# A change to a kernel

A Trainium2 kernel in raw Bass. Each change is traced through the code before it is run; then its result is given, and at the end why.

## The inputs

From the reference program:

~~~python
kernel_name = 'mk_perceiver_d1_seqx_r8_58e566'
~~~

The reference program's inputs, by name, type and shape:

~~~text
x: float32 [32, 64, 256]
ctx_2048: float32 [32, 1601, 256]
L0_xattn_wq: float32 [256, 256]
L0_xattn_bq: float32 [256]
L0_xattn_wkv: float32 [512, 256]
L0_xattn_bkv: float32 [512]
L0_xattn_wp: float32 [256, 256]
L0_xattn_bp: float32 [256]
L0_attn_x_proj_w: float32 [160, 256]
L0_attn_dt_proj_w: float32 [256, 128]
L0_attn_dt_proj_b: float32 [256]
L0_attn_A_log: float32 [256, 16]
L0_attn_D_param: float32 [256]
L0_ffn_gate_w: float32 [64, 256]
L0_ffn_w_gate: float32 [64, 96, 256]
L0_ffn_w_up: float32 [64, 96, 256]
L0_ffn_w_down: float32 [64, 256, 96]
~~~

## The kernel

This version passes the check below. Parts that the changes do not touch are left out, as marked.

~~~python
from contextlib import ExitStack
import numpy as np
import concourse.bass as bass
from concourse import mybir
F32 = mybir.dt.float32
F32R = mybir.dt.float32r
BF16 = mybir.dt.bfloat16
U32 = mybir.dt.uint32
ALU = mybir.AluOpType
ACT = mybir.ActivationFunctionType
AX = mybir.AxisListType
P = 128
B, N, D = 32, 64, 256
# ... lines 14 to 16 left out
TOK = B * N
PAIRS = TOK // P
HG = 8
STRIPS = 4
KT = (M + P - 1) // P
NS, R = 16, 128
E, TOPK, FF = 64, 8, 96
CAP = 2 * TOK * TOPK // E
CT = CAP // P
# ... lines 26 to 28 left out
SLOTS = STEPS * STRIPS
V_UNITS = [[2 * u, 2 * u + 1] for u in range(KT // 2 - 1)] + [[KT - 1], [KT - 3, KT - 2]]
BANKS = 3
WIDTHS = [4, 3, 3, 3]
# ... lines 33 to 36 left out
XW = D + 2 * TOPK
NO_PLACE = TOK * TOPK
# ... lines 39 to 56 left out
def group(n, k):
    first = sum(WIDTHS[(n + 1 + j) % STRIPS] for j in range(k))
    return range(first, first + WIDTHS[(n + 1 + k) % STRIPS])
# ... lines 60 to 68 left out
def small_at(G, place):
# ... lines 70 to 72 left out
    for name in MIX.get((slot, place), []):
# ... lines 74 to 122 left out
def after(eng, sem, value):
    if isinstance(value, int) and value <= 0:
        return
    eng.wait_ge(sem, value)
class Chain:
    def __init__(self, eng, sem, turn, per, pause=None):
        self.eng, self.sem, self.base, self.per, self.n, self.pause = eng, sem, turn * per, per, 0, pause
    def __call__(self, ins):
        self.n += 1
        ins.then_inc(self.sem, 1)
        self.eng.wait_ge(self.sem, self.base + self.n)
    def carried(self, ins=None):
# ... lines 135 to 137 left out
        self.eng.memset(self.pause, 0.0).then_inc(self.sem, 1)
    def end(self):
        assert self.n == self.per, self.n
def mixer_phase(nc, io, dram):
    with ExitStack() as ctx:
        def sb(name, shape, dt=F32):
            return ctx.enter_context(nc.sbuf_tensor("sb_" + name, shape, dt))
        def sem(name):
            return ctx.enter_context(nc.semaphore(name))
# ... lines 147 to 149 left out
        ctx_t = [sb(f"ctx{n}", [P, DT, MC]) for n in range(2)]
        xpT = sb("xpT", [P, DT, R + 2 * NS])
        dpT = sb("dpT", [P, D])
        gateT = sb("gateT", [P, DT, E])
# ... lines 154 to 159 left out
        ident = sb("ident", [P, P])
        headmask = sb("headmask", [P, 2])
        before = sb("before", [P, P], BF16)
        ones = sb("ones", [P, P], BF16)
        iota_e = sb("iota_e", [P, E])
# ... lines 165 to 204 left out
        row3 = sb("row3", [P, XW])
        ln3 = row3[:, 0:D]
        tokid = sb("tokid", [P, TOPK])
        none = sb("none", [P, 4 * XW])
        ln3T = oqT
        pr = sb("pr", [P, E])
        pr2 = sb("pr2", [P, E])
        sel = sb("sel", [P, E], BF16)
        slotv = sb("slotv", [P, E])
        base_e = sb("base_e", [P, E])
        top = sb("top", [P, TOPK])
        topi = sb("topi", [P, TOPK], U32)
        topf = sb("topf", [P, 5, TOPK])
        junk = sb("junk", [P, TOPK, E])
        sc_idx = sb("sc_idx", [P, TOPK], U32)
        scores_all = dram["scores_sb"]
        S = ctx.enter_context(nc.psum_tensor("S", [P, 2048], F32))
        ring = [ctx.enter_context(nc.psum_tensor(f"W{n}", [P, 512], F32)) for n in range(BANKS)]
        O = ctx.enter_context(nc.psum_tensor("O", [P, 512], F32))
# ... lines 224 to 232 left out
        x_in = sem("x_in")
# ... lines 234 to 264 left out
        block = ctx.enter_context(nc.Block())
        wq_load = (wq_rows, io["wq"].rearrange("(k p) i -> p k i", p=P))
        kv_loads = (
            (wkv_in[:], io["wkvT"].rearrange("(k p) o -> p k o", p=P)),
            (q_cols[:], io["bq"]), (pair_cols[:], io["bk"]),
        )
        loads = (
            (wp_rows, io["wp"].rearrange("(k p) i -> p k i", p=P)),
            (xpT[:], io["xpT"].rearrange("(k p) o -> p k o", p=P)),
            (dpT[:], io["dpT"]),
            (gateT[:], io["gateT"].rearrange("(k p) o -> p k o", p=P)),
            (cols[:, 0, :], io["dtb"]), (cols[:, 1, :], io["Dp"]),
            (bv_row[:], io["bv"].partition_broadcast(P)),
            (bp_row[:], io["bp"].partition_broadcast(P)),
            (A[:], io["A_log"].rearrange("(h p) n -> p h n", p=P)),
# ... lines 280 to 286 left out
        def _(sp):
            def x_rows(i):
                return io["x"][bass.ds(i * P, P), :]
            def load_ctx(i, b):
                sp.dma_start(ctx_t[b][:], io["ctxT"][bass.ds(2 * i + b, 1)].rearrange("o (k p) m -> p (o k) m", p=P)).then_inc(ctx_in[b], 16)
            sp.dma_start(*wq_load).then_inc(wq_in, 16)
            sp.dma_start(x_q[:], x_rows(0)).then_inc(x_in, 16)
            for dst, src in kv_loads:
                sp.dma_start(dst, src).then_inc(kv_in, 16)
            load_ctx(0, 0)
            for dst, src in loads:
                sp.dma_start(dst, src).then_inc(w_in, 16)
            load_ctx(0, 1)
            def deal_queries(pair, half):
                sp.wait_ge(q_up, pair + 1)
                after(sp, s_done, pair * SLOTS - SLOTS // 2 * (1 - half))
# ... lines 303 to 306 left out
            def clear(n):
                rows = E * CAP // CLEARS
                sp.dma_start(dram["xe"][n * rows:(n + 1) * rows, :].rearrange("(a p c) d -> p a (c d)", p=P, c=4),
                             none[:].unsqueeze(1).to_broadcast([P, rows // (4 * P), 4 * XW])).then_inc(xe_clear, 16)
            def clear_y(n):
                rows = TOK * TOPK // Y_CLEARS
                sp.dma_start(dram["y"][n * rows:(n + 1) * rows, :].rearrange("(a p c) d -> p a (c d)", p=P, c=4),
# ... lines 314 to 316 left out
            for G in range(END):
# ... lines 318 to 328 left out
                if slot == 0 and nxt:
                    sp.wait_ge(ring_full, full_at("XQ", i))
                    sp.dma_start(x_q[:], x_rows(i + 1)).then_inc(x_in, 16)
                if slot == 3 and 1 <= i <= PAIRS:
                    after(sp, dve_up, dve_at(i - 2, "X2"))
# ... lines 334 to 337 left out
                if m == 2 and p is not None:
                    sp.wait_ge(ring_free["dve"], free_at("xp", p))
                    sp.dma_start(dram["bc"], BCT[:]).then_inc(bc_out, 16)
                    sp.wait_ge(bc_out, 16 * (p + 1))
                    for part, landed in enumerate((b_in, c_in)):
                        own = slice(part * NS, (part + 1) * NS)
                        sp.dma_start(BC[:, own, :].rearrange("p n t -> p (n t)"),
                                     dram["bc"][own, :].rearrange("n t -> (n t)").partition_broadcast(P)).then_inc(landed, 16)
                if m == 13 and p is not None:
                    sp.wait_ge(dve_up, dve_at(p, "LN3"))
                    sp.dma_start(dram["x3"][bass.ds(p * P, P), :], x3[:]).then_inc(x3_out, 16)
# ... lines 349 to 351 left out
        def _(pool):
            pool.memset(ident[:], 0.0).then_inc(consts, 1)
# ... lines 354 to 359 left out
            pool.iota(iota_e[:], [[1, E]], base=0, channel_multiplier=0,
                      allow_small_or_imprecise_dtypes=True).then_inc(consts, 1)
            pool.iota(base_e[:], [[CAP, E]], base=0, channel_multiplier=0,
                      allow_small_or_imprecise_dtypes=True).then_inc(consts, 1)
            pool.iota(tokid[:], [[1, TOPK]], base=-NO_PLACE, channel_multiplier=TOPK,
                      allow_small_or_imprecise_dtypes=True).then_inc(consts, 1)
            pool.wait_ge(consts, 9)
            pool.affine_select(out=ident[:], in_=ident[:], compare_op=ALU.not_equal, fill=1.0, base=0,
# ... lines 368 to 379 left out
            def part_q(i):
                pool.wait_ge(q_f_up, i + 1)
                for half in range(2):
                    after(pool, q_in[half], 16 * 2 * QUADS * i)
# ... lines 384 to 389 left out
                pool.tensor_tensor(q_lo[:], q_own[:], q_hi[:].bitcast(F32), ALU.subtract).then_inc(q_up, 1)
# ... lines 391 to 400 left out
            def scatter(p, part):
                if p == 0 and part == 0:
                    pool.wait_ge(xe_clear, 16 * CLEARS)
                if part == 0:
                    pool.wait_ge(routed, p + 1)
                    pool.tensor_tensor(pause_p[:], neg_half[:], neg_half[:], ALU.add).then_inc(idx_seen, 1)
                    pool.wait_ge(idx_seen, p + 1)
                for t in range(part * TOPK // 4, (part + 1) * TOPK // 4):
                    pool.indirect_dma_start(
                        dram["xe"], bass.IndirectOffsetOnAxis(ap=sc_idx[:, t:t + 1], axis=0),
                        row3[:], None, bounds_check=E * CAP - 1, oob_is_err=False).then_inc(scattered, 16)
# ... lines 412 to 436 left out
            pool.wait_ge(scattered, 16 * TOPK * PAIRS)
        @block.tensor
        def _(pe):
# ... lines 440 to 445 left out
            def turn_w(rows, bank, parts):
                pe.wait_ge(wq_set, parts)
                for k in range(DT):
                    for o in range(DT):
                        ins = pe.transpose(bank[:, (k * DT + o) * P:(k * DT + o + 1) * P],
                                           rows[:, o, k * P:(k + 1) * P], ident[:])
                ins.then_inc(w_mm, 1)
            def turn_x(pair):
                W = take("XQ", pair)
                pe.wait_ge(lnq_up, pair + 1)
                for k in range(DT):
                    ins = pe.transpose(W[:, k * P:(k + 1) * P], lnq[:, k * P:(k + 1) * P], ident[:])
# ... lines 458 to 484 left out
            def scores(n):
# ... lines 486 to 489 left out
                after(pe, exp_done, n)
# ... lines 491 to 498 left out
            def turn(G, k):
                n = G - 1
                W = take("T", G, k)
                if k == 0:
                    pe.wait_ge(exp_done, n + 1)
                for at, t in enumerate(group(n, k)):
                    ins = pe.transpose(W[0:keys_in(t), at * P:(at + 1) * P],
                                       probs[n % 2][:, t * P:t * P + keys_in(t)], ident[:])
                ins.then_inc(ring_full, 1)
            def times_v(G):
                strips = in_flight(G)
                if G <= ALL_STRIPS:
# ... lines 511 to 513 left out
                    after(pe, ot_up, G - STRIPS)
# ... lines 515 to 525 left out
            def turn_o(step):
                W = take("O", step)
                pe.wait_ge(ot_up, (step + 1) * STRIPS)
                pe.transpose(W[:, 0:P], OT[step % 2][:], ident[:]).then_inc(ring_full, 1)
            def turn_two(p, name, src, ready, value):
                W = take(name, p)
                pe.wait_ge(ready, value)
                for k in range(DT):
                    ins = pe.transpose(W[:, k * P:(k + 1) * P], src(k), ident[:])
                ins.then_inc(ring_full, 1)
            def rest(name, p):
# ... lines 537 to 565 left out
                if name == "logits":
                    W = take("logits", p)
                    pe.wait_ge(ring_free["dve"], free_at("ln3T", p))
                    for k in range(DT):
                        ins = pe.matmul(W[:, 0:E], ln3T[:, k, :], gateT[:, k, :], start=(k == 0), stop=(k == DT - 1))
                    ins.then_inc(ring_full, 1)
                if name == "pos":
                    W = take("pos", p)
                    pe.wait_ge(dve_up, dve_at(p, "SEL"))
                    pe.matmul(W[:, 0:E], before[:], sel[:], start=True, stop=True)
                    pe.matmul(W[:, E:2 * E], ones[:], sel[:], start=True, stop=True).then_inc(ring_full, 1)
# ... lines 577 to 591 left out
            def small(G, place):
                for name, n in small_at(G, place):
# ... lines 594 to 601 left out
            for G in range(END):
                if G < ALL_STRIPS:
                    scores(G)
                if 0 < G <= ALL_STRIPS:
                    turn(G, 0)
                    turn(G, 1)
                if G % SLOTS in NO_VALUES:
                    if 0 < G <= ALL_STRIPS:
                        turn(G, 2)
                        turn(G, 3)
# ... lines 612 to 614 left out
                else:
# ... lines 616 to 618 left out
                    if 0 < G <= ALL_STRIPS:
                        turn(G, 2)
                        turn(G, 3)
# ... lines 622 to 628 left out
        def _(act):
            act.preload_act_table_set("natural_log_exp_and_others")
            def k_up(n):
                _, g, s = step_of(n)
                act.wait_ge(ring_full, full_at("K", n))
                after(act, s_done, n - STRIPS + 1)
                act.activation(K_hi[:, s, 0:CK], ring[bank_of("K", n)][:, 0:CK], ACT.Identity,
                               bias=pair_cols[:, g * STRIPS + s:g * STRIPS + s + 1]).then_inc(k_hi_up, 1)
            def turned(G, k):
                n = G - 1
                act.wait_ge(ring_full, full_at("T", G, k))
                after(act, pv_done, G - 1)
                wide = len(group(n, k)) * P
                act.activation(probsT[k][n % (k + 1)][:, 0:wide], ring[bank_of("T", G, k)][:, 0:wide], ACT.Copy)\
# ... lines 643 to 650 left out
            def ot_up_(n):
# ... lines 652 to 655 left out
                act.activation(OT[n // STRIPS % 2][32 * s:32 * s + 32, :], O[32 * s:32 * s + 32, 0:P], ACT.Copy).then_inc(ot_up, 1)
# ... lines 657 to 707 left out
        def _(dve):
# ... lines 709 to 715 left out
            def rounded(link, out, rows, s0):
                link(dve.tensor_scalar(out, rows, st[:, s0 + 1:s0 + 2], MAGIC, ALU.mult, ALU.add))
                link(dve.tensor_scalar(out, out, MAGIC, 127.0, ALU.subtract, ALU.min))
                return dve.tensor_scalar(out, out, -127.0, st[:, s0:s0 + 1], ALU.max, ALU.mult)
            def moments(link, x, s0, bn0):
                link.carried(dve.bn_stats(st[:, bn0:bn0 + 6], x))
                link(dve.bn_aggr(st[:, bn0 + 6:bn0 + 8], st[:, bn0:bn0 + 6]))
                return dve.tensor_scalar(st[:, s0:s0 + 1], st[:, bn0 + 7:bn0 + 8], EPS, None, ALU.add)
# ... lines 724 to 746 left out
            def moments_q(pair):
                link = Chain(dve, dve_q, pair, Q_LINKS, pause_q[:])
                dve.wait_ge(x_in, 16 * (pair + 1))
                moments(link, x_q[:], 0, 32).then_inc(var_up, 1)
                return link
            def norm_q(pair, link):
                dve.wait_ge(rstd_up, pair + 1)
                link(dve.tensor_scalar(lnq[:], x_q[:], st[:, 38:39], st[:, 1:2], ALU.subtract, ALU.mult))
# ... lines 755 to 760 left out
            def q_out(pair):
                dve.wait_ge(ring_full, full_at("Q", pair))
                after(dve, q_up, pair)
                for g in range(DT):
                    ins = dve.tensor_scalar(q_f[:, :, g, :], bank("Q", pair)[:, g * P:(g + 1) * P].rearrange("p (b n) -> p b n", b=2),
                                            q_cols[:, g:g + 1], DH ** -0.5, ALU.add, ALU.mult)
# ... lines 767 to 769 left out
            def k_low(n):
                _, g, s = step_of(n)
                dve.wait_ge(k_hi_up, n + 1)
                dve.scalar_tensor_tensor(K_lo[:, s, 0:CK], bank("K", n)[:, 0:CK],
                                         pair_cols[:, g * STRIPS + s:g * STRIPS + s + 1],
                                         K_hi[:, s, 0:CK].bitcast(F32), ALU.add, ALU.subtract).then_inc(ring_free["dve"], 1)
            def v_up(pair, b, unit):
                tiles = V_UNITS[unit]
                dve.wait_ge(ring_full, full_at("V", pair, b, unit))
                if pair > 0:
                    last = (pair - 1) * SLOTS + (b + 1) * 2 * STRIPS
                    dve.wait_ge(pv_done, max(multiplied_at(n, t) for n in range(last - STRIPS, last) for t in tiles))
# ... lines 782 to 803 left out
            def copy_out(name, p, dst):
                dve.wait_ge(ring_full, full_at(name, p))
                dve.tensor_copy(dst, bank(name, p)[:, 0:D]).then_inc(ring_free["dve"], 1)
            def scan_unit(p, unit, link):
# ... lines 808 to 813 left out
                dve.tensor_tensor_scan(flat, abar[q].rearrange("p n t -> p (n t)"), flat, 0.0,
                                       ALU.mult, ALU.add).then_inc(dve_up, 1)
# ... lines 816 to 819 left out
            def sum_unit(p, unit, link):
                h, q = divmod(unit, NS // QS)
                mine = bx[:, q * QS:(q + 1) * QS, :]
                link(dve.tensor_tensor(mine[:, 0:2, :], mine[:, 0:2, :], mine[:, 2:4, :], ALU.add))
                link(dve.tensor_tensor(mine[:, 0, :], mine[:, 0, :], mine[:, 1, :], ALU.add))
                if q == 0:
                    dve.scalar_tensor_tensor(y[:, h, :], ln2T[:, h, :], cols[:, DP, h:h + 1], mine[:, 0, :], ALU.mult, ALU.add)\
                       .then_inc(dve_y, 1)
                else:
                    dve.wait_ge(dve_y, p * UNITS + unit)
                    dve.tensor_tensor(y[:, h, :], y[:, h, :], mine[:, 0, :], ALU.add).then_inc(dve_y, 1)
            def up(ins):
                ins.then_inc(dve_up, 1)
            def rest_a(p, m, link):
                if m == 2:
                    copy_out("ln2T", p, ln2T[:].rearrange("p k t -> p (k t)"))
                if m == 3:
                    W = bank("dt", p)
                    dve.wait_ge(ring_full, full_at("dt", p))
                    link(dve.tensor_scalar(z[:, 0, :], W[:, 0:P], cols[:, DTB, 0:1], None, ALU.add))
                    dve.tensor_scalar(z[:, 1, :], W[:, P:2 * P], cols[:, DTB, 1:2], None, ALU.add).then_inc(ring_free["dve"], 1)
                    dve.wait_ge(ring_free["dve"], free_at("dt", p))
                    up(dve.scalar_tensor_tensor(negz, z[:], -1.0, z[:], ALU.mult, ALU.min))
                if m == 13:
                    after(dve, x3_out, 16 * p)
                    dve.wait_ge(ring_full, full_at("yT", p))
                    dve.tensor_tensor(x3[:], bank("yT", p)[:, 0:D], x2[:], ALU.add).then_inc(ring_free["dve"], 1)
# ... lines 847 to 858 left out
            def rest_b(p, m, link):
                if m == 0:
                    dve.wait_ge(ring_free["dve"], free_at("O", p * STEPS + 3))
                    link(dve.tensor_tensor(oq[:], o_tok[:], bv_row[:], ALU.add))
                    up(quantise(link, oq[:], oq[:], 4))
                if m == 1:
                    dve.wait_ge(xr_in, 16 * (p + 1))
                    link(dve.tensor_tensor(x_res[:], x_res[:], bp_row[:], ALU.add))
                    after(dve, x3_out, 16 * p)
                    dve.wait_ge(ring_full, full_at("proj", p))
                    dve.tensor_tensor(x2[:], bank("proj", p)[:, 0:D], x_res[:], ALU.add).then_inc(ring_free["dve"], 1)
# ... lines 870 to 874 left out
                    up(dve.tensor_scalar(st[:, 8:9], st[:, 47:48], EPS, None, ALU.add))
                    dve.wait_ge(pool_up, pool_at(p, "R2"))
                    up(dve.tensor_scalar(ln2[:], x2[:], st[:, 46:47], st[:, 9:10], ALU.subtract, ALU.mult))
                if m == 2:
                    after(dve, bc_out, 16 * p)
# ... lines 880 to 883 left out
                if m == 3:
                    dve.wait_ge(act_up, act_at(p, "EXPZ"))
                    up(dve.tensor_scalar(ez1, ez, 1.0, None, ALU.add))
                    dve.wait_ge(dve_up, dve_at(p, "EZ"))
                    link(dve.scalar_tensor_tensor(negz, ez1, 1.0, ez, ALU.subtract, ALU.subtract))
                    dve.wait_ge(act_up, act_at(p, "LNZ"))
                    link(dve.tensor_tensor(negz, lz, negz, ALU.subtract))
                    link(dve.scalar_tensor_tensor(dt_[:], z[:], 0.0, negz, ALU.max, ALU.add))
                    up(dve.tensor_tensor(u[:], dt_[:], ln2T[:], ALU.mult))
                if m == 13:
                    dve.wait_ge(pool_up, pool_at(p, "R3"))
                    after(dve, scattered, 16 * TOPK * p)
                    up(dve.tensor_scalar(ln3, x3[:], st[:, 54:55], st[:, 17:18], ALU.subtract, ALU.mult))
                if m == 14:
                    dve.wait_ge(ring_full, full_at("logits", p))
                    up(dve.tensor_reduce(st[:, 24:25], bank("logits", p)[:, 0:E], AX.X, ALU.max, negate=True))
                    dve.tensor_copy(pr2[:], bank("logits", p)[:, 0:E]).then_inc(ring_free["dve"], 1)
            def rest_c(p, m, link):
                if m == 15:
                    W = bank("pos", p)
                    dve.wait_ge(ring_full, full_at("pos", p))
                    link(dve.tensor_tensor(slotv[:], W[:, 0:E], base_e[:], ALU.add))
                    dve.tensor_tensor(base_e[:], W[:, E:2 * E], base_e[:], ALU.add).then_inc(ring_free["dve"], 1)
# ... lines 907 to 910 left out
            def route_begin(p):
                link = Chain(dve, dve_r, p, ROUTE_LINKS)
                link(dve.tensor_copy(idx, topi[:]))
                for t in range(TOPK):
# ... lines 915 to 917 left out
            def route_end(p, link):
                link(dve.scalar_tensor_tensor(pos, idx, -float(CAP), slot_, ALU.mult, ALU.add))
                link(dve.tensor_scalar(ok, pos, float(CAP), None, ALU.is_lt))
                link(dve.tensor_tensor(scores_all[:, bass.ds(p * TOPK, TOPK)], top[:], ok, ALU.mult))
                link(dve.tensor_scalar(row3[:, D:D + TOPK], idx, 1.0, None, ALU.add))
                link(dve.tensor_scalar(row3[:, D + TOPK:XW], tokid[:], float(p * P * TOPK), None, ALU.add))
                link(dve.tensor_scalar(out_, ok, -float(2 * E * CAP), float(2 * E * CAP), ALU.mult, ALU.add))
                dve.tensor_tensor(out_, out_, slot_, ALU.add).then_inc(dve_r, 1)
                dve.wait_ge(dve_r, p * ROUTE_LINKS + ROUTE_LINKS)
                after(dve, scattered, 16 * TOPK * p)
                dve.tensor_copy(sc_idx[:], out_).then_inc(routed, 1)
            q_link = moments_q(0)
            dve.wait_ge(wq_in, 16)
            for k in range(DT):
                round_w(wq_rows, k)
            norm_q(0, q_link)
            round_q(q_link)
            turned_wq()
            dve.wait_ge(kv_in, 16 * len(kv_loads))
            for name, n in START:
                if name == "K":
                    k_low(n)
                elif name == "XQ":
                    x_up(0)
                else:
                    q_out(0)
            dve.wait_ge(w_in, 16 * len(loads))
            for unit in range(len(V_UNITS)):
                v_up(0, 0, unit)
                if unit in (1, 3):
                    round_w(wp_rows, unit // 2)
            turned_wp()
            dve.wait_ge(wq_set, 4)
            dve.wait_ge(lowest, QUADS - 1)
            for G in range(END):
                i, slot = divmod(G, SLOTS)
                p, m = mixer_at(G)
                mix, nxt = p is not None, i + 1 < PAIRS
                v = values_at(G)
                for job in small_at(G, 0) if slot in FREED_FIRST else []:
                    if job[0] == "O":
                        norm_o(job[1])
                    if job[0] == "oqT":
                        copy_out("oqT", p, oqT[:].rearrange("p k t -> p (k t)"))
                if G < ALL_STRIPS:
                    strip_max(G)
                if m == 0:
                    link = Chain(dve, dve_b, p, B_LINKS, pause[:]) if mix else None
                for job in small_at(G, 0) if slot not in FREED_FIRST else []:
                    if job[0] == "O":
                        norm_o(job[1])
                if slot == 8 and nxt:
                    x_up(i + 1)
                if mix and m < 15:
                    rest_a(p, m, link)
                if v:
                    v_up(*v)
                if slot == 8 and i >= 2:
                    route_end(i - 2, route_link)
                if mix and m == 15:
                    rest_a(p, m, link)
                if mix:
                    rest_b(p, m, link)
                    if 0 <= m - FIRST_DECAY - 1 < UNITS:
                        scan_unit(p, m - FIRST_DECAY - 1, link)
                        if m - FIRST_DECAY - 1 not in SUMMED_LATE:
                            sum_unit(p, m - FIRST_DECAY - 1, link)
                if slot == 6 and i >= 2:
                    route_link = route_begin(i - 2)
                if G + STRIPS < ALL_STRIPS:
                    k_low(G + STRIPS)
                if slot == 8 and nxt:
                    q_out(i + 1)
                if mix:
                    if m - FIRST_DECAY - 1 in SUMMED_LATE:
                        sum_unit(p, m - FIRST_DECAY - 1, link)
                    rest_c(p, m, link)
                if slot == 1 and nxt:
                    q_link = moments_q(i + 1)
                if slot == 2 and nxt:
                    norm_q(i + 1, q_link)
                if slot == 4 and nxt:
                    round_q(q_link)
                if mix and m == 15:
                    link.end()
            route_end(PAIRS - 1, route_begin(PAIRS - 1))
def expert_phase(nc, io, dram):
    with ExitStack() as ctx:
        def sb(name, shape, dt=F32):
            return ctx.enter_context(nc.sbuf_tensor("sb_" + name, shape, dt))
# ... lines 1008 to 1019 stand in the diff
        x_hi, x_lo = ([sb(f"x_{m}{n}", [P, DT, CAP], F32R) for n in range(2)] for m in ("hi", "lo"))
        sg = sb("sg", [FF, CAP])
        hid = sb("hid", [FF, CAP])
        hid_hi, hid_lo = ([sb(f"hid_{m}{n}", [FF, CAP], F32R) for n in range(2)] for m in ("hi", "lo"))
        wd_hi, wd_lo = ([sb(f"wd_{m}{n}", [FF, D], F32R) for n in range(2)] for m in ("hi", "lo"))
        ys = [sb(f"ys{n}", [P, CT, D]) for n in range(DEEP)]
# ... lines 1026 to 1032 stand in the diff
        w_hi_up = sem("w_hi_up")
        w_lo_up = sem("w_lo_up")
        x_in = [sem(f"ex_in{n}") for n in range(2)]
        xt_done = sem("xt_done")
        x_hi_up = sem("x_hi_up")
        x_lo_up = sem("x_lo_up")
        g_done = sem("g_done")
        gu_done = sem("gu_done")
        sg_up = sem("sg_up")
        hid_up = sem("hid_up")
        hid_hi_up = sem("hid_hi_up")
# ... lines 1044 to 1086 stand in the diff
            pool.wait_ge(e_const, 1)
# ... lines 1088 to 1216 stand in the diff
            return ctx.enter_context(nc.sbuf_tensor("sb_" + name, shape, dt))
        def sem(name):
            return ctx.enter_context(nc.semaphore(name))
        DEEP = 4
        ON_PE = 4
        HERE = TOPK - ON_PE
        STEPS_HERE = HERE + 1
        ident = sb("ident3", [P, P])
        acc = dram["x3_sb"]
        rows = [sb(f"rows{n}", [P, TOPK, D]) for n in range(DEEP)]
        diag = [sb(f"diag{n}", [P, ON_PE, P]) for n in range(2)]
        summed = [ctx.enter_context(nc.psum_tensor(f"summed{n}", [P, D], F32)) for n in range(2)]
        scores = dram["scores_sb"]
        y_in = [sem(f"cy_in{n}") for n in range(DEEP)]
        o_out = [sem(f"o_out{n}") for n in range(DEEP)]
        ident_up = sem("ident_up")
        diag_up = sem("diag_up")
        sum_up = sem("sum_up")
        acc_up = sem("acc_up")
        block = ctx.enter_context(nc.Block())
        def score(i, t):
            return scores[:, i * TOPK + t:i * TOPK + t + 1]
        @block.gpsimd
        def _(pool):
            pool.memset(ident[:], 0.0).then_inc(ident_up, 1)
            pool.wait_ge(ident_up, 1)
            pool.affine_select(out=ident[:], in_=ident[:], compare_op=ALU.not_equal, fill=1.0, base=0,
                               pattern=[[-1, P]], channel_multiplier=1).then_inc(ident_up, 1)
        @block.scalar
        def _(act):
            act.wait_ge(ident_up, 2)
            for i in range(PAIRS):
                if i >= 2:
                    act.wait_ge(sum_up, i - 1)
                for k in range(ON_PE):
                    ins = act.activation(diag[i % 2][:, k, :], ident[:], ACT.Copy, scale=score(i, HERE + k))
                ins.then_inc(diag_up, 1)
        @block.tensor
        def _(pe):
            for i in range(PAIRS):
                n, turn = i % DEEP, i // DEEP + 1
                pe.wait_ge(diag_up, i + 1)
                if i >= 2:
                    pe.wait_ge(acc_up, STEPS_HERE * (i - 1))
                pe.wait_ge(y_in[n], 16 * turn)
                for k in range(ON_PE):
                    ins = pe.matmul(summed[i % 2][:], diag[i % 2][:, k, :], rows[n][:, HERE + k, :],
                                    start=(k == 0), stop=(k == ON_PE - 1))
                ins.then_inc(sum_up, 1)
        @block.sync
        def _(sp):
            def load(i):
                n = i % DEEP
                after(sp, acc_up, STEPS_HERE * (i - DEEP + 1))
                sp.dma_start(rows[n][:], dram["y"][i * P * TOPK:(i + 1) * P * TOPK, :].rearrange("(p k) d -> p k d", p=P)).then_inc(y_in[n], 16)
            for i in range(DEEP - 1):
                load(i)
            for i in range(PAIRS):
                if i + DEEP - 1 < PAIRS:
                    load(i + DEEP - 1)
                sp.wait_ge(acc_up, STEPS_HERE * (i + 1))
                sp.dma_start(out[i * P:(i + 1) * P, :], acc[:, i, :]).then_inc(o_out[i % DEEP], 16)
            for n in range(DEEP):
                sp.wait_ge(o_out[n], 16 * (PAIRS // DEEP))
        @block.vector
        def _(dve):
            dve.wait_ge(dram["x3_in"], 16)
            for i in range(PAIRS):
                n, turn = i % DEEP, i // DEEP + 1
                dve.wait_ge(y_in[n], 16 * turn)
                for t in range(HERE):
                    dve.scalar_tensor_tensor(acc[:, i, :], rows[n][:, t, :], score(i, t), acc[:, i, :],
                                             ALU.mult, ALU.add).then_inc(acc_up, 1)
                    dve.wait_ge(acc_up, i * STEPS_HERE + t + 1)
                dve.wait_ge(sum_up, i + 1)
                dve.tensor_tensor(acc[:, i, :], summed[i % 2][:], acc[:, i, :], ALU.add).then_inc(acc_up, 1)
def perceiver(nc, ins, out):
    with ExitStack() as ctx:
        dram = {
            "bc": nc.dram_tensor("bc_scratch", (2 * NS, P), F32).ap(),
            "x3": nc.dram_tensor("x3_scratch", (TOK, D), F32).ap(),
            "xe": nc.dram_tensor("xe_scratch", (E * CAP, XW), F32).ap(),
            "y": nc.dram_tensor("y_scratch", (TOK * TOPK, D), F32).ap(),
            "scores_sb": ctx.enter_context(nc.sbuf_tensor("scores_all", [P, PAIRS * TOPK], F32)),
        }
        mixer_phase(nc, ins, dram)
        dram["x3_sb"] = ctx.enter_context(nc.sbuf_tensor("x3_all", [P, PAIRS, D], F32))
        dram["x3_in"] = ctx.enter_context(nc.semaphore("x3_in"))
        expert_phase(nc, ins, dram)
        combine_phase(nc, ins, dram, out)
def laid_out(inputs):
# ... lines 1308 to 1316 left out
    return {
# ... lines 1318 to 1326 left out
        "wgu": np.concatenate([a["L0_ffn_w_gate"].transpose(0, 2, 1), a["L0_ffn_w_up"].transpose(0, 2, 1)], axis=2),
        "wdT": a["L0_ffn_w_down"].transpose(0, 2, 1),
# ... lines 1329 to 1333 left out
    arrays, ins = {}, {}
# ... lines 1335 to 1337 left out
        ins[name] = nc.dram_tensor(name, a.shape, mybir.dt.from_np(a.dtype), kind="ExternalInput").ap()
# ... lines 1339 to 1342 left out
~~~

## The check

Each version is built for the chip and then run in the instruction-level simulator with its race detector on. The run must end, and the outputs must be finite and agree with the reference within bounds. A version can fail by a data race, a semaphore race, a deadlock, NaN or inf, wrong values, a read of memory that it has not written, or a refusal by the build. The simulator fills memory that was never written with NaN and refuses most reads of bytes that still belong to an earlier tile. The race detector takes semaphore waits and drains, with what follows from them, as order. Queue order serves between TensorE's matmuls and transposes, except in the row-tile case below; on another engine it does not order a compute instruction's write after an earlier compute instruction's read, whatever the distance. It also counts as data races, when nothing orders them, two engines on one PSUM bank and 32-partition quadrant, reads included; two matmuls from different row tiles of one tiling mode into one bank and quadrant; and two Pool instructions in which different Q7 cores both read or both write the same 16 partitions, the cores being counted from each operand's start partition. A wait on an engine's compute instruction covers its earlier compute instructions. Most reads of SBUF or PSUM bytes last written under another tensor's name are refused, padding included.

## Change 1, to the kernel above

~~~diff
--- before.py
+++ after.py
@@ -1008,12 +1008,14 @@
         def sem(name):
             return ctx.enter_context(nc.semaphore(name))
         X3_AT = E // 2
+        AHEAD = 2
         DEEP = 4
+        PLACES = 2 * DEEP
         ident = sb("ident2", [P, P])
         xg = [sb(f"xg{n}", [P, CT, XW]) for n in range(2)]
         match = sb("match", [P, CT, TOPK])
         place = sb("place", [P, CT])
-        places = [sb(f"places{n}", [P, CT], U32) for n in range(4)]
+        places = [sb(f"places{n}", [P, CT], U32) for n in range(PLACES)]
         wgu = [sb(f"wgu{n}", [P, DT, 2 * FF]) for n in range(2)]
         wd = [sb(f"wd{n}", [FF, D]) for n in range(2)]
         w_hi, w_lo = ([sb(f"w_{m}{n}", [P, DT, 2 * FF], F32R) for n in range(2)] for m in ("hi", "lo"))
@@ -1026,7 +1028,7 @@
         XT = [ctx.enter_context(nc.psum_tensor(f"XT{k}", [P, CAP], F32)) for k in range(DT)]
         G = ctx.enter_context(nc.psum_tensor("G", [P, CAP], F32))
         U = ctx.enter_context(nc.psum_tensor("U", [P, CAP], F32))
-        Y = [ctx.enter_context(nc.psum_tensor(f"Y{k}", [P, 2, D], F32)) for k in range(2)]
+        Y = ctx.enter_context(nc.psum_tensor("Y", [P, CT, D], F32))
         e_const = sem("e_const")
         wgu_in = [sem(f"wgu_in{n}") for n in range(2)]
         wd_in = [sem(f"wd_in{n}") for n in range(2)]
@@ -1044,43 +1046,38 @@
         wd_hi_up = sem("wd_hi_up")
         down_lo_up = sem("down_lo_up")
         y_done = sem("y_done")
-        y_up = [sem("y_up_act"), sem("y_up_dve")]
+        y_up = sem("y_up")
         y_out = [sem(f"y_out{n}") for n in range(DEEP)]
         match_up = sem("match_up")
         place_sum = sem("place_sum")
         places_up = sem("places_up")
         block = ctx.enter_context(nc.Block())
-        def over_experts(eng, body):
-            for e in range(E):
-                body(e, e % 2)
-        def first(e):
-            return isinstance(e, int) and e == 0
-        def last(e):
-            return isinstance(e, int) and e == E - 1
+        def in_count(e):
+            return 16 * (e // 2 + 1)
         def rows_out(e):
             return 16 * CT * (e // DEEP)
-        def in_count(e, n, each=16):
-            return (e - n) * (each // 2) + each
         @block.sync
         def _(sp):
-            def load_x(e, n):
+            def load_x(e):
                 after(sp, xt_done, DT * (e - 1))
                 after(sp, match_up, e - 1)
-                sp.dma_start(xg[n][:], dram["xe"][bass.ds(e * CAP, CAP), :].rearrange("(p c) d -> p c d", p=P)).then_inc(x_in[n], 16)
-            def load_gu(e, n):
+                sp.dma_start(xg[e % 2][:], dram["xe"][e * CAP:(e + 1) * CAP, :].rearrange("(p c) d -> p c d", p=P)).then_inc(x_in[e % 2], 16)
+            def load_gu(e):
                 after(sp, w_lo_up, e - 1)
-                sp.dma_start(wgu[n][:], io["wgu"][bass.ds(e, 1)].rearrange("o (k p) f -> p (o k) f", p=P)).then_inc(wgu_in[n], 16)
-            def body(e, n):
-                if not last(e):
-                    load_x(e + 1, 1 - n)
-                    load_gu(e + 1, 1 - n)
+                sp.dma_start(wgu[e % 2][:], io["wgu"][e:e + 1].rearrange("o (k p) f -> p (o k) f", p=P)).then_inc(wgu_in[e % 2], 16)
+            def load_d(e):
+                after(sp, down_lo_up, e - 1)
+                sp.dma_start(wd[e % 2][:], io["wdT"][e:e + 1].rearrange("o f d -> (o f) d")).then_inc(wd_in[e % 2], 16)
+            for e in range(AHEAD):
+                load_x(e)
+                load_gu(e)
+            for e in range(E):
+                if e + AHEAD < E:
+                    load_x(e + AHEAD)
+                    load_gu(e + AHEAD)
                 if e == X3_AT:
                     sp.dma_start(dram["x3_sb"][:], dram["x3"].rearrange("(i p) d -> p i d", p=P)).then_inc(dram["x3_in"], 16)
-                after(sp, down_lo_up, e - 1)
-                sp.dma_start(wd[n][:], io["wdT"][bass.ds(e, 1)].rearrange("o f d -> (o f) d")).then_inc(wd_in[n], 16)
-            load_x(0, 0)
-            load_gu(0, 0)
-            over_experts(sp, body)
+                load_d(e)
         @block.gpsimd
         def _(pool):
             pool.memset(ident[:], 0.0).then_inc(e_const, 1)
@@ -1088,129 +1085,120 @@
             pool.affine_select(out=ident[:], in_=ident[:], compare_op=ALU.not_equal, fill=1.0, base=0,
                                pattern=[[-1, P]], channel_multiplier=1).then_inc(e_const, 1)
             pool.wait_ge(e_const, 2)
-            def body(e, n):
+            for e in range(E):
                 pool.wait_ge(places_up, e + 1)
-                for m in range(2):
-                    pool.wait_ge(y_up[m], e + 1)
+                pool.wait_ge(y_up, e + 1)
                 for c in range(CT):
                     pool.indirect_dma_start(
-                        dram["y"], bass.IndirectOffsetOnAxis(ap=places[e % 4][:, c:c + 1], axis=0),
+                        dram["y"], bass.IndirectOffsetOnAxis(ap=places[e % PLACES][:, c:c + 1], axis=0),
                         ys[e % DEEP][:, c, :], None, bounds_check=TOK * TOPK - 1, oob_is_err=False).then_inc(y_out[e % DEEP], 16)
-            over_experts(pool, body)
             for n in range(DEEP):
                 pool.wait_ge(y_out[n], rows_out(E))
         @block.tensor
         def _(pe):
-            def turn(e, n):
-                pe.wait_ge(x_in[n], in_count(e, n))
+            def turn(e):
+                pe.wait_ge(x_in[e % 2], in_count(e))
                 after(pe, x_lo_up, DT * e)
                 for k in range(DT):
                     for c in range(CT):
-                        ins = pe.transpose(XT[k][:, c * P:(c + 1) * P], xg[n][:, c, k * P:(k + 1) * P], ident[:])
+                        ins = pe.transpose(XT[k][:, c * P:(c + 1) * P], xg[e % 2][:, c, k * P:(k + 1) * P], ident[:])
                     ins.then_inc(xt_done, 1)
-            def gate_up(e, n):
+            def gate_up(e):
                 pe.wait_ge(w_lo_up, e + 1)
                 pe.wait_ge(x_lo_up, DT * (e + 1))
                 after(pe, hid_up, e)
                 for m, (dst, done) in enumerate(((G, g_done), (U, gu_done))):
                     products = [(w, x, k) for w, x in ((w_hi, x_hi), (w_lo, x_hi), (w_hi, x_lo)) for k in range(DT)]
                     for p, (w, x, k) in enumerate(products):
-                        ins = pe.matmul(dst[0:FF, :], w[n][:, k, m * FF:(m + 1) * FF], x[n][:, k, :],
+                        ins = pe.matmul(dst[0:FF, :], w[e % 2][:, k, m * FF:(m + 1) * FF], x[e % 2][:, k, :],
                                         start=(p == 0), stop=(p == len(products) - 1))
                     ins.then_inc(done, 1)
-            def down(e, n):
+            def down(e):
                 pe.wait_ge(down_lo_up, e + 1)
-                for m in range(2):
-                    after(pe, y_up[m], e)
+                after(pe, y_up, e)
                 products = ((hid_hi, wd_hi), (hid_lo, wd_hi), (hid_hi, wd_lo))
                 for c in range(CT):
                     for p, (h, w) in enumerate(products):
-                        ins = pe.matmul(Y[c // 2][:, c % 2, :], h[n][:, c * P:(c + 1) * P], w[n][:],
+                        ins = pe.matmul(Y[:, c, :], h[e % 2][:, c * P:(c + 1) * P], w[e % 2][:],
                                         start=(p == 0), stop=(p == len(products) - 1))
                 ins.then_inc(y_done, 1)
             pe.wait_ge(e_const, 2)
-            turn(0, 0)
-            def body(e, n):
-                gate_up(e, n)
-                if not last(e):
-                    turn(e + 1, 1 - n)
-                if not first(e):
-                    down(e - 1, 1 - n)
-            over_experts(pe, body)
-            down(E - 1, (E - 1) % 2)
+            for e in range(AHEAD):
+                turn(e)
+            for e in range(E):
+                gate_up(e)
+                if e + AHEAD < E:
+                    turn(e + AHEAD)
+                if e > 0:
+                    down(e - 1)
+            down(E - 1)
         @block.scalar
         def _(act):
-            def split(e, n):
-                act.wait_ge(wgu_in[n], in_count(e, n))
+            def split(e):
+                act.wait_ge(wgu_in[e % 2], in_count(e))
                 after(act, gu_done, e - 1)
-                act.activation(w_hi[n][:], wgu[n][:], ACT.Copy).then_inc(w_hi_up, 1)
+                act.activation(w_hi[e % 2][:], wgu[e % 2][:], ACT.Copy).then_inc(w_hi_up, 1)
                 for k in range(DT):
                     act.wait_ge(xt_done, DT * e + k + 1)
-                    act.activation(x_hi[n][:, k, :], XT[k][:], ACT.Copy).then_inc(x_hi_up, 1)
-            def split_down(e, n):
-                act.wait_ge(wd_in[n], in_count(e, n))
+                    act.activation(x_hi[e % 2][:, k, :], XT[k][:], ACT.Copy).then_inc(x_hi_up, 1)
+            def split_down(e):
+                act.wait_ge(wd_in[e % 2], in_count(e))
                 after(act, y_done, e - 1)
-                act.activation(wd_hi[n][:], wd[n][:], ACT.Copy).then_inc(wd_hi_up, 1)
+                act.activation(wd_hi[e % 2][:], wd[e % 2][:], ACT.Copy).then_inc(wd_hi_up, 1)
                 act.wait_ge(hid_up, e + 1)
-                act.activation(hid_hi[n][:], hid[:], ACT.Copy).then_inc(hid_hi_up, 1)
-            def out(e, n):
+                act.activation(hid_hi[e % 2][:], hid[:], ACT.Copy).then_inc(hid_hi_up, 1)
+            def out(e):
                 act.wait_ge(y_done, e + 1)
                 after(act, y_out[e % DEEP], rows_out(e))
-                act.activation(ys[e % DEEP][:, 0:2, :], Y[0][:], ACT.Copy).then_inc(y_up[0], 1)
-            def body(e, n):
+                act.activation(ys[e % DEEP][:], Y[:], ACT.Copy).then_inc(y_up, 1)
+            for e in range(AHEAD):
+                split(e)
+            for e in range(E):
                 act.wait_ge(g_done, e + 1)
                 after(act, hid_up, e)
                 act.activation(sg[:], G[0:FF, :], ACT.Silu).then_inc(sg_up, 1)
-                split_down(e, n)
-                if not last(e):
-                    split(e + 1, 1 - n)
-                if not first(e):
-                    out(e - 1, 1 - n)
-            split(0, 0)
-            over_experts(act, body)
-            out(E - 1, (E - 1) % 2)
+                split_down(e)
+                if e + AHEAD < E:
+                    split(e + AHEAD)
+                if e > 0:
+                    out(e - 1)
+            out(E - 1)
         @block.vector
         def _(dve):
-            def split(e, n):
+            def split(e):
                 dve.wait_ge(w_hi_up, e + 1)
-                dve.tensor_tensor(w_lo[n][:], wgu[n][:], w_hi[n][:].bitcast(F32), ALU.subtract).then_inc(w_lo_up, 1)
+                dve.tensor_tensor(w_lo[e % 2][:], wgu[e % 2][:], w_hi[e % 2][:].bitcast(F32), ALU.subtract).then_inc(w_lo_up, 1)
                 for k in range(DT):
                     dve.wait_ge(x_hi_up, DT * e + k + 1)
-                    dve.tensor_tensor(x_lo[n][:, k, :], XT[k][:], x_hi[n][:, k, :].bitcast(F32), ALU.subtract)\
+                    dve.tensor_tensor(x_lo[e % 2][:, k, :], XT[k][:], x_hi[e % 2][:, k, :].bitcast(F32), ALU.subtract)\
                        .then_inc(x_lo_up, 1)
-            def split_down(e, n):
+            def split_down(e):
                 dve.wait_ge(wd_hi_up, e + 1)
-                dve.tensor_tensor(wd_lo[n][:], wd[n][:], wd_hi[n][:].bitcast(F32), ALU.subtract)
+                dve.tensor_tensor(wd_lo[e % 2][:], wd[e % 2][:], wd_hi[e % 2][:].bitcast(F32), ALU.subtract)
                 dve.wait_ge(hid_hi_up, e + 1)
-                dve.tensor_tensor(hid_lo[n][:], hid[:], hid_hi[n][:].bitcast(F32), ALU.subtract).then_inc(down_lo_up, 1)
-            def find_places(e, n):
-                dve.wait_ge(x_in[n], in_count(e, n))
-                dve.scalar_tensor_tensor(match[:], xg[n][:, :, D:D + TOPK], float(e + 1), xg[n][:, :, D + TOPK:XW],
+                dve.tensor_tensor(hid_lo[e % 2][:], hid[:], hid_hi[e % 2][:].bitcast(F32), ALU.subtract).then_inc(down_lo_up, 1)
+            def find_places(e):
+                dve.wait_ge(x_in[e % 2], in_count(e))
+                dve.scalar_tensor_tensor(match[:], xg[e % 2][:, :, D:D + TOPK], float(e + 1), xg[e % 2][:, :, D + TOPK:XW],
                                          ALU.is_equal, ALU.mult).then_inc(match_up, 1)
                 dve.wait_ge(match_up, e + 1)
                 dve.tensor_reduce(place[:], match[:], AX.X, ALU.add).then_inc(place_sum, 1)
-                after(dve, y_out[e % DEEP], rows_out(e))
+                if e >= PLACES:
+                    dve.wait_ge(y_out[e % DEEP], rows_out(e - DEEP))
                 dve.wait_ge(place_sum, e + 1)
-                dve.tensor_scalar(places[e % 4][:], place[:], float(NO_PLACE), None, ALU.add).then_inc(places_up, 1)
-            def out(e, n):
-                dve.wait_ge(y_done, e + 1)
-                after(dve, y_out[e % DEEP], rows_out(e))
-                dve.tensor_copy(ys[e % DEEP][:, 2:4, :], Y[1][:]).then_inc(y_up[1], 1)
-            def body(e, n):
+                dve.tensor_scalar(places[e % PLACES][:], place[:], float(NO_PLACE), None, ALU.add).then_inc(places_up, 1)
+            for e in range(AHEAD):
+                split(e)
+                find_places(e)
+            for e in range(E):
                 dve.wait_ge(gu_done, e + 1)
                 dve.wait_ge(sg_up, e + 1)
                 dve.tensor_tensor(hid[:], U[0:FF, :], sg[:], ALU.mult).then_inc(hid_up, 1)
-                if not last(e):
-                    split(e + 1, 1 - n)
-                split_down(e, n)
-                if not last(e):
-                    find_places(e + 1, 1 - n)
-                if not first(e):
-                    out(e - 1, 1 - n)
-            split(0, 0)
-            find_places(0, 0)
-            over_experts(dve, body)
-            out(E - 1, (E - 1) % 2)
+                if e + AHEAD < E:
+                    split(e + AHEAD)
+                split_down(e)
+                if e + AHEAD < E:
+                    find_places(e + AHEAD)
 def combine_phase(nc, io, dram, out):
     with ExitStack() as ctx:
         def sb(name, shape, dt=F32):
~~~

### Trace

**Step 1. Hunks in order.**
- Constants: `AHEAD = 2`, `PLACES = 2 * DEEP` = 8; `places` grows from 4 to 8 tiles of [128, 4] U32.
- PSUM: two `Y` tensors become one `Y` [P, CT, D]; `y_up` becomes one semaphore. `over_experts`, `first` and `last` go; `in_count(e)` is 16·(e//2+1).
- SP: `load_x` and `load_gu` run two experts ahead; `load_d(e)` comes last in the trip.
- Pool: one `y_up` wait, `places[e % PLACES]`.
- PE: `turn(0)`, `turn(1)` up front, `turn(e + AHEAD)` in the body; `down` writes `Y[:, c, :]`.
- ACT: two `split` calls up front; `out` copies all four tiles.
- DVE: `split` and `find_places` two ahead; `out` is gone; the `y_out` wait in `find_places` changes.

**Step 2. Shapes and banks.** CAP = 2·2048·8/64 = 512, CT = 4, D = 256, and DT = 2 from 256 = DT·128. `XT0`, `XT1`, `G` and `U` take 2 KiB each, so `Y` starts at 8 KiB and takes 4·256·4 = 4 KiB, two banks. `Y[:, c, :]` is 1 KiB, so c = 0,1 lie in the first bank and c = 2,3 in the second, and no matmul crosses a bank. The groups run one after another; a later `start` in the same bank only clears bits of a group already closed. The ACT copy reads 1024 fp32 per partition, within ScalarE's PSUM limit of 4K, and the Trainium skill's advanced-details page lets one instruction read several banks. The extra `places` hold 64 bytes per partition.

**Step 3. Loads against readers.** Does `load_x(2)` overwrite `xg[0]` too early? It waits `after(sp, xt_done, DT * (e - 1))` = 2 and `match_up` 1: both transposes of expert 0 and its match are done. `load_x(63)` waits `xt_done` 124 and `match_up` 62, the end of expert 61, the previous tenant. `load_gu(2)` waits `w_lo_up` 1, and w_lo(0) follows w_hi(0). `load_d(2)` waits `down_lo_up` 1, after both readers of `wd[0]`. `in_count`: e = 0,1 give 16, e = 2,3 give 32, e = 63 gives 512, equal to 32 loads. Each reload follows its earlier consumer, so increments of two loads do not mix.

**Step 4. Does the two-ahead order deadlock?** SP trip e needs `turn(e)`, `find_places(e)`, `split(e)` and `split_down(e-2)`, all from body e-2 or the prologue. Prologue: PE `turn(1)` waits `x_lo_up` 2 from DVE `split(0)`; ACT `split(1)` waits `xt_done` 3. Body 0: `gate_up(0)` needs `w_lo_up` 1 and `x_lo_up` 2; `turn(2)` needs `x_lo_up` 4, from the prologue; ACT gives `w_hi_up` 3 after `split_down(0)`, which needs only `hid_up` 1, issued by DVE before its `split(2)`. Body 30: `down(29)` needs `down_lo_up` 30 from DVE body 29 and `y_up` 29 from ACT `out(28)` in ACT body 29. The last `down(63)` needs `down_lo_up` 64 and `y_up` 63. No cycle appears.

**Step 5. Two-deep compute buffers.** ACT writes `w_hi[0]` and `x_hi[0]` for expert 2 after `gu_done` 1; that matmul group had waited for w_lo and x_lo. DVE writes `w_lo[0]` and `x_lo[0]` for expert 2 after its body-0 wait on `gu_done` 1. `turn(e)` waits `x_lo_up` 2e, covering both readers of each `XT`. `hid_hi` and `wd_hi` follow `y_done` e-1; `hid_lo` and `wd_lo` inherit that through `hid_hi_up` and `wd_hi_up`. These are ordered.

**Step 6. `places`, `ys`, `y_out`.** `places[e % 8]` is reused by e = 8, which waits `rows_out(4)` = 64 on `y_out[0]`: expert 0's four scatters. For e = 63 the wait is 64·(59//4) = 896 = 14 experts, ending at expert 55. Could expert 4's increments fill the first 64? Its scatter waits `y_up` 5, and `out(4)` first waits 64 there, so no. `ys` is covered by that same wait.

**Step 7. What went with DVE `out` and the moved `find_places`.** The old trip e ended with `find_places(e + 1)`, which held `dve.wait_ge(match_up, ...)` on DVE's own instruction, and with `out`. Both stood between the read of `hid` in `dve.tensor_tensor(hid_lo[e % 2][:], hid[:], ...)` and the next write `dve.tensor_tensor(hid[:], U[0:FF, :], sg[:], ALU.mult)`. Old trip 62 still ran `find_places(63)`, so the final pair was ordered.

**Step 8. The same pair in the new loop.** Trip 0: after hid_lo(0) comes `find_places(2)` with `match_up` 3; a wait on an engine's compute instruction covers its earlier compute instructions, so hid(1) follows hid_lo(0). Trip 30 likewise through `find_places(32)`, and trip 61 through `find_places(63)`. In trip 62, `if e + AHEAD < E` is 64 < 64, false. The sequence becomes: wait `hid_hi_up` 63, hid_lo(62) reading `hid` with `down_lo_up` 63, then wait `gu_done` 64, wait `sg_up` 64, write `hid`.

**Step 9. Does either wait imply hid_lo(62) finished?** `gu_done` 64 comes from `gate_up(63)`, which waits `w_lo_up` 64, `x_lo_up` 128 and `hid_up` 63; all precede hid_lo(62). PE's preceding `down(61)` waits `down_lo_up` 62, one short; `down(62)` stands after `gate_up(63)`. `sg_up` 64 follows `g_done` 64 and `hid_up` 63; ACT's preceding `out(61)` waits `y_done` 62. Nothing awaits `down_lo_up` 63 before the write. ACT's own read of `hid` is ordered by `hid_hi_up` 63, but the DVE read is not. Under the check, VectorE queue order does not order a write after an earlier read, so [96, 512] of `hid` is in a race.

**Step 10. Remaining DVE scratch.** `match` is rewritten after the `place_sum` wait covering its reduce; `place` is rewritten after a `match_up` wait that covers the earlier `places` write. Both hold.

**Step 11. Forecast.** The forecast is a data race on `hid` between hid_lo of expert 62 and the product of expert 63. It is missing on every schedule because no wait path exists. Build, deadlock, counts and values otherwise trace clean.

Verdict before the run: it fails with a data race (chance of passing: 12 in 100).

### Result

The version failed with a data race.

~~~text
RaceCondition: Single-core race (core 0)
WRITE(sb_hid) without proper synchronization with prior op READ(sb_hid) which is DVE instruction #3549, but this WRITE is only synchronized with DVE instructions through #3547.
Prior Instruction I-36957 : DVE TensorTensor wait:S[hid_hi_up]>=63 out=[dt.float32r@sb_hid_lo0_set:[[512, 96], [1, 512]]] in=[dt.float32@sb_hid_set:[[512, 96], [1, 512]], dt.float32@sb_hid_hi0_set:[[512, 96], [1, 512]]] op=AluOpType.subtract  update:S[down_lo_up]++1
Current Instruction I-36960 : DVE TensorTensor wait:S[sg_up]>=64 out=[dt.float32@sb_hid_set:[[512, 96], [1, 512]]] in=[dt.float32@U_set:[[512, 96], [1, 512]], dt.float32@sb_sg_set:[[512, 96], [1, 512]]] op=AluOpType.mult  update:S[hid_up]++1
~~~

## Trying a fix

Step 9 found this fault. The READ, DVE #3549, waits `hid_hi_up` 63 and is hid_lo(62); the WRITE waits `sg_up` 64 and is expert 63's product. Coverage through #3547 stops short of it. The write needs `down_lo_up` 63, generally `e`.

~~~diff
--- before.py
+++ after.py
@@ -1194,4 +1194,5 @@
                 dve.wait_ge(gu_done, e + 1)
                 dve.wait_ge(sg_up, e + 1)
+                after(dve, down_lo_up, e)
                 dve.tensor_tensor(hid[:], U[0:FF, :], sg[:], ALU.mult).then_inc(hid_up, 1)
                 if e + AHEAD < E:
~~~

Before expert `e` overwrites `hid`, DVE now waits for all `e` hid_lo subtractions; expert 0 skips the wait. Trip `e - 1` issued the last of them earlier on DVE, so no cycle arises, and the next increment comes after the wait. No memory or semaphore is added. The remaining risk is a fault in the last trip or the combine phase, hidden by the stop; the counts there trace clean. Chance of passing: 94 in 100.

The patched version passed the check.

The pass confirms that the patch cures the fault: the last write of `hid` now waits for the read before it. It adds an order only in trip 63, because `match_up` already ordered the earlier trips, and takes back none of the change. The forecast's remaining risk did not come true. The printed lines show no other place to mend; the patched version was not run on a chip.

## Why change 1 failed

The deciding rule is the check's: on VectorE, queue order does not order a write after an earlier read, whatever the distance. A `match_up` wait inside `find_places` had protected `hid` as a side effect, and it went with the last guarded call.

The Trainium skill's page "PSUM — Partial Sum Buffer" calls the VectorE queue strict FIFO, and its page "VectorE: DVE Perf Modes" reports stale reads after same-engine writes with no semaphore between; whether a chip would be harmed here is unclear.

The trace in hindsight. The forecast was right, and steps 7 to 9 decided it. Step 4 is false where it says `split_down(0)` "needs only `hid_up` 1": it also waits `wd_in[0]` for 16, from `load_d(0)` in SP trip 0, which needs only prologue work ahead of it, so no cycle follows. DT = 2 was inferred, its line being left out. The patched version's pass shows no deadlock and no further race that this check can see.

To carry over. When a loop's look-ahead grows, run the trips in which the guarded calls stop, and list for each buffer that one engine both reads and rewrites which wait inside those calls had ordered its next write after its last read.
